# A change to a kernel

A Trainium2 kernel in raw Bass. Each change is traced through the code before it is run; then its result is given, and at the end why.

## The inputs

From the reference program:

~~~python
kernel_name = 'mk_adaln_d1_jaxref_r8_f4a0f6'
~~~

The reference program's inputs, by name, type and shape:

~~~text
L0_attn_x: float32 [2, 1024, 256]
L0_attn_Wq: float32 [256, 2048]
L0_attn_bq: float32 [2048]
L0_attn_Wk: float32 [256, 2048]
L0_attn_bk: float32 [2048]
L0_attn_Wv: float32 [256, 2048]
L0_attn_bv: float32 [2048]
L0_attn_Wo: float32 [2048, 256]
L0_attn_bo: float32 [256]
L0_ffn_wq_gate: int32 [704, 256]
L0_ffn_s_gate: float32 [704]
L0_ffn_wq_up: int32 [704, 256]
L0_ffn_s_up: float32 [704]
L0_ffn_wq_down: int32 [256, 704]
L0_ffn_s_down: float32 [256]
L0_c: float32 [2, 256]
L0_wmod: float32 [256, 1536]
~~~

## The kernel

This version passes the check below. Parts that the changes do not touch are left out, as marked.

~~~python
from contextlib import ExitStack
import numpy as np
import concourse.bass as bass
from concourse import mybir
F32 = mybir.dt.float32
F32R = mybir.dt.float32r
BF16 = mybir.dt.bfloat16
I32 = mybir.dt.int32
ALU = mybir.AluOpType
ACT = mybir.ActivationFunctionType
AX = mybir.AxisListType.X
P = 128
BATCH, SEQ, DIM = 2, 1024, 256
HEADS, DH = 16, 128
INNER = HEADS * DH
HID = 704
TOK = BATCH * SEQ
KT = DIM // P
NQ = SEQ // P
NTT = TOK // P
CH = 512
# ... lines 22 to 27 stand in the diff
EPS = 1e-5
SCALE = DH ** -0.5
WHOLE = 256.0
ZERO_POINT = 128.0
MASKED = -3.0e38
COL_BQ, COL_BK, COL_BV = 0, HEADS, 2 * HEADS
COL_C = 3 * HEADS
# ... lines 35 to 39 left out
MOD_SA, MOD_CA, MOD_SB, MOD_CB, MOD_GA, MOD_GB = (KT * j for j in range(6))
LATE_PAIRS = [(which, p) for p in range(HM // 2) for which in range(2)]
DOWN_PAIRS = HM // 2
GU = 8
# ... lines 44 to 54 left out
P_BLOCKS = 18
T_GROUPS = [(t + 4) // 4 for t in ORDER]
T_FIRST = [sum(T_GROUPS[:s]) for s in range(NQ)]
# ... lines 58 to 67 left out
VECTOR_PLAN = """max:0 turn:6.0- turn:7.0- turn:7.1- max:1 low:P0- add:K0+ max:2 turn:0.0 add:Q0+ low:P1- max:3
        sum:W00- turn:1.0 max:4 sum:W01- turn:1.1 turn:2.0 sum:W10- max:5 turn:3.0 sum:W11- add:K1+ turn:3.1
        turn:4.0 max:6 low:V0 add:Q1+ low:V1 max:7 turn:5.0 turn:5.1"""
# ... lines 71 to 139 left out
FIRST_QK = [("qk", 0, 1, 0), ("qk", 0, 0, 0), ("qk", 0, 1, 1), ("qk", 0, 0, 1)]
# ... lines 141 to 148 left out
class Span:
    def __init__(self, first, last, i=None):
# ... lines 151 to 158 left out
    def rank(self, piece, more=0):
        return self.count(RANK[piece] + more, PER_PASS[piece[0]])
    def bank(self, piece):
        return PIECE_AT[piece] % 2
# ... lines 163 to 173 left out
def build(nc, x, wq, bq, wk, bk, wv, bv, wo, bo, wq_gate, s_gate, wq_up, s_up, wq_down, s_down, c, wmod,
          cos, sin, out):
    with ExitStack() as ctx:
        def sem(name):
            return ctx.enter_context(nc.semaphore(name))
        base = (nc.sbuf_base + 31) // 32 * 32
        KB = 1024
        A_HTH, A_HTL, A_Y = 0, 16 * KB, 32 * KB
        A_QK, A_V, A_PT = 48 * KB, 80 * KB, 112 * KB
        A_W, A_ROPE, A_RAW, A_P, A_SMALL = 148 * KB, 172 * KB, 188 * KB, 194 * KB, 194 * KB + 512 * P_BLOCKS
        A_WO, A_O = A_W + 12 * KB, A_W + 16 * KB
        small_at = [A_SMALL]
        def at(name, offset, shape, dt):
            return nc.alloc_sbuf_tensor_at(name, shape, dt, offset=base + offset)
# ... lines 188 to 204 left out
        wo_lo = at("wo_lo", A_WO + 2 * KB, [P, 2, DIM], F32R)
        o_hi = at("o_hi", A_O, [P, 2, CH], F32R)
        o_lo = at("o_lo", A_O + 4 * KB, [P, 2, CH], F32R)
        cos_sb = at("cos_sb", A_ROPE, [P, SEQ], F32)
        sin_sb = at("sin_sb", A_ROPE + 4 * KB, [P, SEQ], F32)
        straight = at("straight", A_ROPE + 8 * KB, [P, 2, CH], F32)
        swapped = at("swapped", A_ROPE + 12 * KB, [P, 2, CH], F32)
        w_raw = at("w_raw", A_RAW, [P, 3, KT, 2 * DH], F32)
        wo_raw = at("wo_raw", A_RAW + 4 * KB, [P, 2, DIM], F32)
        probs = at("probs", A_P, [P, P_BLOCKS * P], F32)
        ident = small("ident", [P, P], F32)
# ... lines 216 to 233 left out
        x_in = at("x_in", A_QK, [P, NTT, DIM], F32)
        wmod_a = at("wmod_a", A_QK + 24 * KB, [P, KT, 4, DIM], F32)
        xn = at("xn", A_PT, [P, NTT, DIM], F32)
        h32 = at("h32", A_PT + 28 * KB, [P, 4, CH], F32)
        wmod_g = at("wmod_g", A_V + 8 * KB, [P, KT, 2, DIM], F32)
        wo_all = at("wo_all", A_Y, [P, HEADS, DIM], F32)
        straight_b = at("straight_b", A_V + 24 * KB, [P, 2, CH], F32)
        swapped_b = at("swapped_b", A_V + 28 * KB, [P, 2, CH], F32)
        b_rows = at("b_rows", A_P, [3 * HEADS, P], F32)
        c_rows = at("c_rows", A_P + 512, [BATCH * KT, P], F32)
        s_rows = at("s_rows", A_P + 1024, [SROWS, P], F32)
        bo_wide = at("bo_wide", A_P + 1536, [P, DIM], F32)
        x2 = at("x2", A_QK, [P, NTT, DIM], F32)
        int_main = [at("int_gate", A_HTH, [P, 4, DIM], I32), at("int_up", A_HTH + 8 * KB, [P, 4, DIM], I32)]
# ... lines 248 to 258 stand in the diff
        g_row = [at("ga_row", A_V + 22 * KB, [P, BATCH, DIM], F32), at("gb_row", A_QK + 22 * KB, [P, BATCH, DIM], F32)]
        xn2 = [at("xn2_0", A_HTL + 4 * KB, [P, 4, DIM], F32), at("xn2_1", A_HTL + 12 * KB, [P, 4, DIM], F32),
               at("xn2_2", A_V + 24 * KB, [P, 4, DIM], F32), at("xn2_3", A_V + 28 * KB, [P, 4, DIM], F32)]
        gu = [at("gu_a", A_ROPE + 11 * KB, [P, 2, CH], F32), at("gu_b", A_PT + 32 * KB, [P, 2, CH], F32)]
        gu_hi = at("gu_hi", A_PT, [P, GU, CH], F32R)
        gu_lo = at("gu_lo", A_PT + 2 * KB * GU, [P, GU, CH], F32R)
        tanh_g = at("tanh_g", A_P, [P, 2, CH], F32)
        silu_g = at("silu_g", A_P + 4 * KB, [P, 2, CH], F32)
        half_sgu = small("half_sgu", [P, HM], F32)
        half_sg = small("half_sg", [P, HM], F32)
        guess = small("guess", [P, NTT], I32)
# ... lines 270 to 274 left out
        wide = small("wide", [1, 1], I32)
        assert base + small_at[0] <= nc.sbuf_usable_end, (base + small_at[0], nc.sbuf_usable_end)
        ps_s = ctx.enter_context(nc.psum_tensor("ps_s", [P, 2, SEQ], F32))
        ps_t = ctx.enter_context(nc.psum_tensor("ps_t", [P, 2, CH], F32))
        ps_r = ctx.enter_context(nc.psum_tensor("ps_r", [P, 2, CH], F32))
# ... lines 280 to 333 left out
        ints_ready = [sem(f"int_{x}_ready") for x in ("gate", "up", "rest", "down")]
# ... lines 335 to 341 left out
        wf_ready = [sem(f"f_{x}_ready") for x in ("gate", "up", "rest", "down")]
        late_full = sem("late_full")
        late_ready = sem("late_ready")
        down_full = sem("down_full")
        down_ready = sem("down_ready")
        gate_made = sem("gate_made")
        up_made = sem("up_made")
        tanh_g_ready = sem("tanh_g_ready")
        gu_ready = sem("gu_ready")
        gu_hi_ready = sem("gu_hi_ready")
        gu_split = sem("gu_split")
# ... lines 353 to 369 left out
        def late_span(n):
            which, p = LATE_PAIRS[n]
            first = 2 * p * P
# ... lines 373 to 377 left out
        def gu_at(n, size):
            return gu[n % GU_F32 // 2][0:size, n % 2, :]
# ... lines 380 to 391 left out
        def _(sp):
            def load_w(j, n):
                if j == WO:
                    src = wo_t[:, bass.ds(n * 2, 2), :]
                else:
                    src = w_t[j][:, :, bass.ds(n * 2 * DH, 2 * DH)]
                sp.dma_start(w_buffers[j][0], src).then_inc(raw_ready[j], 16)
            def load_x(n):
                sp.dma_start(x_in[:, 4 * n:4 * n + 4, :], x_t[:, 4 * n:4 * n + 4, :]).then_inc(x_ready[n], 16)
            def load_mod(j, part, done):
                sp.dma_start(wmod_a[:, :, j, :], wmod_t[:, :, part, :]).then_inc(done, 16)
            sp.dma_start(c_rows[:, :], c.rearrange("b (k p) -> (b k) p", p=P)).then_inc(c_ready, 16)
# ... lines 404 to 414 left out
            sp.dma_start(cos_sb[:, :], cos).then_inc(tables_ready, 16)
            sp.dma_start(sin_sb[:, :], sin).then_inc(tables_ready, 16)
            load_w(WV, 0)
            def swap_halves(ps, piece):
                q = RANK[piece] % 2
                src, dst = rope_buffers(piece)
                sp.wait_ge(straight_ready, ps.rank(piece, 1))
                half = DH // 2
                for a, b in ((0, half), (half, 0)):
                    sp.dma_start(dst[a:a + half, q, :], src[b:b + half, q, :])\
                        .then_inc(first_swapped[RANK[piece]] if piece in FIRST_QK else swapped_ready[q], 16)
            def run(ps):
                for u in ps.units:
                    n = u // UNITS + 1
                    qk = [piece for what, _, piece in unit_plan(TENSOR_PLAN, u) if what == "make" and piece[0] == "qk"]
                    for piece in qk:
                        swap_halves(ps, piece)
                    if n < PAIRS and u % UNITS == 1:
                        for j, shared in ((WK, WK), (WQ, WQ), (WV, WO)):
                            sp.wait_ge(w_ready[shared], ps.passes(n))
                            load_w(j, ps.passes(n))
                    if n < PAIRS and u % UNITS == 2:
                        sp.wait_ge(w_ready[WV], ps.passes(n + 1))
                        load_w(WO, ps.passes(n))
            sp.wait_ge(zeroed, 1)
            for src, r0 in ((s_gate, 0), (s_up, HM)):
                sp.dma_start(s_rows[r0:r0 + HM - 1, :], src[0:(HM - 1) * P].rearrange("(m p) -> m p", p=P))\
                    .then_inc(s_rows_ready, 16)
                sp.dma_start(s_rows[r0 + HM - 1:r0 + HM, 0:HLAST],
                             src[(HM - 1) * P:HID].rearrange("(a p) -> a p", a=1)).then_inc(s_rows_ready, 16)
            sp.dma_start(s_rows[2 * HM:SROWS, :], s_down.rearrange("(k p) -> k p", p=P)).then_inc(s_rows_ready, 16)
            sp.dma_start(wo_all[:, :, :], wo_t).then_inc(wo_all_ready, 16)
            sp.dma_start(bo_wide[:, :], bo.rearrange("(a n) -> a n", a=1).broadcast_to([P, DIM]))\
# ... lines 448 to 452 left out
            for j, part in enumerate((2, 5)):
                sp.dma_start(wmod_g[:, :, j, :], wmod_t[:, :, part, :]).then_inc(wmod_b_ready, 16)
            sp.wait_ge(w_ready[WV], 1)
            load_w(WO, 0)
            run(Span(0, 1))
            with sp.Fori(0, LAST) as i:
                run(Span(1, 1 + UNITS, i))
            sp.wait_ge(piece_made, PIECE_AT[("qk", ALL_UNITS - 3, 0, 1)] + 1)
            for n, src in enumerate((wq_gate, wq_up)):
                sp.dma_start(int_main[n][:, :, :], src[0:4 * P, :].rearrange("(m p) d -> p m d", p=P))\
                    .then_inc(ints_ready[n], 16)
                sp.dma_start(int_rest[:, n, 0, :], src[4 * P:5 * P, :]).then_inc(ints_ready[2], 16)
                sp.dma_start(int_rest[0:HLAST, n, 1, :], src[5 * P:HID, :]).then_inc(ints_ready[2], 16)
# ... lines 466 to 472 stand in the diff
            sp.wait_ge(scores_ready, (ALL_UNITS - 1) * NQ)
            load_x2(0)
            load_x2(1)
            sp.wait_ge(scores_ready, ALL_UNITS * NQ)
            load_x2(2)
            load_x2(3)
            for first, size in OUT_TILES:
                sp.wait_ge(out_ready, first + size)
                sp.dma_start(out_t[:, first:first + size, :], y[:, first:first + size, :]).then_inc(stored, 16)
            sp.wait_ge(stored, 16 * len(OUT_TILES))
        @block.gpsimd
        def _(pool):
            pool.memset(s_rows[:, :], 0.0).then_inc(zeroed, 1)
            pool.memset(largest[:, :], 0.0).then_inc(largest_cleared, 1)
            pool.memset(ident[:, :], 0.0).then_inc(pool_chain, 1)
            pool.memset(mask_wide[:, :], 0.0).then_inc(pool_chain, 1)
            pool.wait_ge(pool_chain, 2)
            pool.affine_select(out=ident[:, :], in_=ident[:, :], compare_op=ALU.not_equal, fill=1.0, base=0,
# ... lines 491 to 493 left out
            def w_low(j, n):
                raw, hi, lo = w_buffers[j]
                pool.wait_ge(w_hi_ready[j], n + 1)
                pool.tensor_tensor(lo, raw, hi.bitcast(F32), ALU.subtract).then_inc(w_ready[j], 1)
# ... lines 498 to 503 left out
            def qk_low(ps, piece):
                _, unit, which, chunk = piece
                pool.wait_ge(qk_hi_ready, ps.rank(piece, 1))
                hi, lo = qk_at(unit % 2, which, chunk * CH, CH)
                pool.tensor_tensor(lo, rope_buffers(piece)[0][:, RANK[piece] % 2, :], hi.bitcast(F32), ALU.subtract)\
# ... lines 509 to 513 left out
            for n, piece in enumerate(FIRST_QK):
# ... lines 515 to 517 left out
            def run(ps):
                for what, x, piece in ps.work(POOL_PLAN):
                    if what == "rotate":
                        rotate(ps, piece)
                    elif what == "low":
# ... lines 523 to 529 left out
            def residual(n, half):
                part = (slice(None), slice(4 * n, 4 * n + 4), slice(None))
                if half == 0:
                    pool.wait_ge(x2_in_ready[n], 16)
                    pool.tensor_tensor(y[part], y[part], g_row[0][:, n // 2, None, :].broadcast_to([P, 4, DIM]), ALU.mult)\
                        .then_inc(pool_chain, 1)
                else:
                    pool.wait_ge(pool_chain, 3 + n)
                    pool.tensor_tensor(x2[part], x2[part], y[part], ALU.add).then_inc(x2_ready, 1)
            pool.wait_ge(g_ready, 1)
            pool.wait_ge(y_added, 1 + 4 * (ALL_UNITS - 2))
            for n in range(NCH // 2):
                residual(n, 0)
                residual(n, 1)
# ... lines 544 to 559 stand in the diff
                pool.tensor_tensor(hT_lo[part], h2_at(n), hT_hi[part].bitcast(F32), ALU.subtract).then_inc(h2_ready, 1)
            for n in range(len(LATE_PAIRS)):
                late_high(n)
            for n in range(DOWN_PAIRS):
                down_high(n)
            h2_low(0)
            h2_low(1)
            def residual_of(n, half):
                if half == 0:
# ... lines 569 to 575 stand in the diff
                    h2_low(LOW_AT[n])
# ... lines 577 to 584 stand in the diff
                raw, hi, _ = w_buffers[j]
                nc.scalar.activation(hi, raw, ACT.Copy).then_inc(w_hi_ready[j], 1)
            def qk_out(ps, piece):
                _, unit, which, _ = piece
                q = RANK[piece] % 2
                act.wait_ge(piece_made, ps.pieces(piece))
                if RANK[piece] >= 4:
# ... lines 592 to 595 left out
                nc.scalar.activation(rope_buffers(piece)[0][:, q, :], ps_r[:, ps.bank(piece), :], ACT.Identity, bias=bias,
                                     scale=SCALE if which == 0 else 1.0).then_inc(straight_ready, 1)
            def gate_out(ps, piece):
                act.wait_ge(piece_made, ps.pieces(piece))
                nc.scalar.activation(g_row[piece[1]][:, :, :],
                                     ps_r[:, ps.bank(piece), :].rearrange("p (b n) -> p b n", b=BATCH), ACT.Copy)\
                    .then_inc(g_ready, 1)
            def qk_high(ps, piece):
                _, unit, which, chunk = piece
                act.wait_ge(qk_sum, ps.rank(piece, 1))
                hi, _ = qk_at(unit % 2, which, chunk * CH, CH)
                nc.scalar.activation(hi, rope_buffers(piece)[0][:, RANK[piece] % 2, :], ACT.Copy).then_inc(qk_hi_ready, 1)
            def v_high(ps, piece):
                _, pb, j = piece
                act.wait_ge(piece_made, ps.pieces(piece))
                nc.scalar.activation(v_hi[:, pb % BATCH, 2 * j:2 * j + 2, :],
                                     ps_r[:, ps.bank(piece), :].rearrange("p (t n) -> p t n", t=2),
                                     ACT.Copy).then_inc(v_hi_ready, 1)
            def o_high(ps, piece):
                act.wait_ge(piece_made, ps.pieces(piece))
                nc.scalar.activation(o_hi[:, piece[2], :], ps_r[:, ps.bank(piece), :], ACT.Copy).then_inc(o_hi_ready, 1)
            def col_out(first, size, n):
                act.wait_ge(cols_turned, n)
                nc.scalar.activation(cols[:, first:first + size], ps_s[:, 0, COLS_BANK[n - 1]:COLS_BANK[n - 1] + size],
                                     ACT.Copy).then_inc(cols_ready, 1)
            def mod_out(n):
                act.wait_ge(mod_made, n + 1)
                first, last = ((MOD_SA, MOD_SB), (MOD_SB, MOD_GB + KT))[n]
                nc.scalar.activation(mod[:, first:last, :],
                                     ps_s[:, 1, CH * n:CH * n + (last - first) * BATCH].rearrange("p (j b) -> p j b", b=BATCH),
                                     ACT.Copy).then_inc(mod_ready, 1)
# ... lines 627 to 629 left out
            def h_out(n):
# ... lines 631 to 634 left out
                src, shift, gain = ps_t[:, n % 2, :], mod[:, k, b:b + 1], mod[:, KT + k, b:b + 1]
# ... lines 636 to 653 left out
            for n, piece in enumerate(FIRST_QK):
# ... lines 655 to 659 left out
            for n, piece in enumerate(FIRST_QK):
# ... lines 661 to 667 left out
            def turn_out(ps, u, step, j):
                k0, k1 = groups_of(ORDER[step])[j]
                act.wait_ge(turned, ps.groups(u, step, j + 1))
                nc.scalar.activation(
                    turned_at(ORDER[step], k0, k1)(pT_hi),
                    ps_t[:, (T_FIRST[step] + j) % 2, 0:(k1 - k0) * P].rearrange("p (k q) -> p k q", q=P),
                    ACT.Copy).then_inc(pT_hi_ready, 1)
            def exponentials(ps, u, step):
                t = ORDER[step]
                act.wait_ge(max_ready, ps.tiles(u, step + 1))
                if u * NQ + step >= 3:
                    act.wait_ge(turned, ps.groups(*divmod(u * NQ + step - 2, NQ)))
                nc.scalar.activation(probs[:, P_AT[step] * P:(P_AT[step] + t + 1) * P], ps_s[:, step % 2, 0:(t + 1) * P],
# ... lines 681 to 687 stand in the diff
                    nc.scalar.activation(f_rest[:, :, 0, :], int_rest[:, :, 0, :], ACT.Copy, bias=-ZERO_POINT)
                    ins = nc.scalar.activation(f_rest[0:HLAST, :, 1, :], int_rest[0:HLAST, :, 1, :], ACT.Copy, bias=-ZERO_POINT)
                else:
                    ins = nc.scalar.activation(f_down[:, :, :], int_down[:, :, :], ACT.Copy, bias=-ZERO_POINT)
                ins.then_inc(wf_ready[which], 1)
# ... lines 693 to 711 stand in the diff
                                     scale=rstd[:, t:t + 1]).then_inc(xn2_ready, 1)
            def h2_parts(n, src):
                k, b = n % KT, n // KT // 2
                shift, gain = mod[:, MOD_SB + k, b:b + 1], mod[:, MOD_CB + k, b:b + 1]
                nc.scalar.activation(h2_at(n), src, ACT.Identity, bias=shift, scale=gain)
                nc.scalar.activation(hT_hi[:, k, n // KT * CH:n // KT * CH + CH], src, ACT.Identity, bias=shift,
                                     scale=gain).then_inc(h2_hi_ready, 1)
            def h_piece_out(ps, piece):
                act.wait_ge(piece_made, ps.pieces(piece))
                h2_parts(piece[1], ps_r[:, ps.bank(piece), :])
# ... lines 722 to 725 left out
            def gate_tanh(n):
                m = n % HM
                size = P if m < HM - 1 else HLAST
                act.wait_ge(gate_made, n + 1)
                if n >= 2:
                    act.wait_ge(gu_ready, n - 1)
                nc.scalar.activation(tanh_g[0:size, n % 2, :], ps_s[0:size, n % 2, 0:CH], ACT.Tanh,
                                     scale=half_sg[0:size, m:m + 1])\
                    .then_inc(tanh_g_ready, 1)
            def gu_high(n):
                m = n % HM
                size = P if m < HM - 1 else HLAST
                act.wait_ge(gu_ready, n + 1)
                if n >= GU:
                    act.wait_ge(down_made, (n - GU) // HM * 2 + 2)
                nc.scalar.activation(gu_hi[0:size, n % GU, :], gu_at(n, size), ACT.Copy).then_inc(gu_hi_ready, 1)
# ... lines 742 to 784 left out
        def _(dve):
# ... lines 786 to 815 left out
            def normalise(src, dst, tiles, done):
                for t in tiles:
                    ins = nc.vector.tensor_scalar(dst(t), src[:, t, :], mv[:, t, 0:1], rstd[:, t:t + 1],
                                                  ALU.subtract, ALU.mult)
                    if t % 4 == 3:
                        ins.then_inc(done, 1)
# ... lines 822 to 845 left out
            def v_low(ps, piece):
                _, pb, j = piece
                dve.wait_ge(v_hi_ready, ps.rank(piece, 1))
                part = (slice(None), pb % BATCH, slice(2 * j, 2 * j + 2), slice(None))
                nc.vector.tensor_tensor(v_lo[part], ps_r[:, ps.bank(piece), :].rearrange("p (t n) -> p t n", t=2),
                                        v_hi[part].bitcast(F32), ALU.subtract).then_inc(v_ready, 1)
            def o_low(ps, piece):
                chunk = piece[2]
                dve.wait_ge(o_hi_ready, ps.rank(piece, 1))
                nc.vector.tensor_tensor(o_lo[:, chunk, :], ps_r[:, ps.bank(piece), :], o_hi[:, chunk, :].bitcast(F32),
                                        ALU.subtract).then_inc(o_ready, 1)
# ... lines 857 to 860 left out
            def first_low(n):
                _, unit, which, chunk = FIRST_QK[n]
                dve.wait_ge(qk_hi_ready, n + 1)
                hi, lo = qk_at(unit % 2, which, chunk * CH, CH)
# ... lines 865 to 890 left out
            nc.vector.tensor_copy(y[:, 1:NTT, :], y[:, 0, None, :].broadcast_to([P, NTT - 1, DIM])).then_inc(y_added, 1)
# ... lines 892 to 904 left out
            def turn_low(ps, u, step, j):
# ... lines 906 to 908 left out
                nc.vector.tensor_tensor(
                    turned_at(t, k0, k1)(pT_lo),
                    ps_t[:, (T_FIRST[step] + j) % 2, 0:(k1 - k0) * P].rearrange("p (k q) -> p k q", q=P),
                    turned_at(t, k0, k1)(pT_hi).bitcast(F32), ALU.subtract).then_inc(pT_ready, 1)
            def wo_add(ps, piece):
                _, u, chunk, j = piece
# ... lines 915 to 937 left out
            def x2_roots(n):
                part = slice(4 * n, 4 * n + 4)
                root_of = guess[:, part].bitcast(F32)
                link(nc.vector.tensor_scalar(guess[:, part], var[:, part].bitcast(I32), 1, None, ALU.arith_shift_right))
# ... lines 942 to 949 left out
            def row_max(ps, u, step):
# ... lines 951 to 954 left out
                rows = ps_s[:, step % 2, 0:n_keys]
                nc.vector.tensor_tensor_reduce(rows, rows, mask_wide[:, SEQ - n_keys:SEQ], -1.0, -MASKED, ALU.add, ALU.min,
                                               accum_out=neg_max[:, t:t + 1]).then_inc(max_ready, 1)
            def weights_max(which):
# ... lines 959 to 963 left out
                elif which == 2:
                    nc.vector.tensor_reduce(largest_rest[:, :], f_rest[:, :, 0, :], AX, ALU.max, apply_absolute_value=True)
                    nc.vector.tensor_reduce(largest_last[0:HLAST, :], f_rest[0:HLAST, :, 1, :], AX, ALU.max,
                                            apply_absolute_value=True)
                else:
                    link(nc.vector.tensor_reduce(largest[:, 6:7], f_down[:, :, :].rearrange("p k h -> p (k h)"), AX, ALU.max,
                                                 apply_absolute_value=True))
                    nc.vector.tensor_reduce(largest_of[:, :], largest[:, :], AX, ALU.max).then_inc(largest_ready, 1)
            def weights_width(ps, piece):
                dve.wait_ge(piece_made, ps.pieces(piece))
                link(nc.vector.tensor_reduce(largest_all[:, :], ps_r[0:1, ps.bank(piece), 0:P], AX, ALU.max))
                nc.vector.tensor_scalar(wide[:, :], largest_all[:, :], WHOLE, None, ALU.is_gt).then_inc(wide_ready, 1)
            def gate_times_up(n):
                m = n % HM
                size = P if m < HM - 1 else HLAST
# ... lines 979 to 988 stand in the diff
                if what == "max":
                    row_max(ps, x, *piece)
                elif what == "largest":
                    weights_max(*piece)
                elif what == "turn":
                    turn_low(ps, x, *piece)
# ... lines 995 to 1011 left out
            def finish(first, size, src):
                part = (slice(None), slice(first, first + size), slice(None))
                link(nc.vector.tensor_tensor(src, src, g_row[1][:, first // NQ, None, :].broadcast_to([P, size, DIM]), ALU.mult))
                ins = nc.vector.tensor_tensor(y[part], src, x2[part], ALU.add)
                ins.then_inc(out_ready, size)
            for n in range(HM, NCH * HM):
# ... lines 1018 to 1023 left out
                if m in (2, 3):
# ... lines 1025 to 1027 left out
                    finish(2 * j, 2, ps_r[:, j % 2, :].rearrange("p (t n) -> p t n", t=2))
            for j in range(4):
                dve.wait_ge(down_made, (NCH - 1) * 2 + j + 1)
                finish(NTT - 4 + j, 1, (ps_r, ps_t)[j // 2][:, j % 2, None, 0:DIM])
        @block.tensor
        def _(pe):
# ... lines 1034 to 1038 left out
            def two(out, stationary, moving, first, last):
                (shi, slo), (mhi, mlo) = stationary, moving
                nc.tensor.matmul(out, shi, mhi, start=first, stop=False)
                if mlo is None:
                    return nc.tensor.matmul(out, slo, mhi, start=False, stop=last)
                return nc.tensor.matmul(out, shi, mlo, start=False, stop=last)
            def wait_bank(ps, piece):
# ... lines 1046 to 1056 left out
                elif old[0] == "late":
                    pe.wait_ge(late_full, old[1] + 1)
                elif old[0] == "down":
                    pe.wait_ge(down_full, old[1] + 1)
# ... lines 1061 to 1068 left out
            def h_at(k, first, size):
                return hT_hi[:, k, first:first + size], hT_lo[:, k, first:first + size]
            def make(ps, piece):
                wait_bank(ps, piece)
                dst = ps_r[:, ps.bank(piece), :]
                if piece[0] == "qk":
                    _, u, which, chunk = piece
                    if u % UNITS == 0 and chunk == 0:
                        pe.wait_ge(w_ready[which], ps.passes(u // UNITS + 1))
                    for k in range(KT):
                        ins = three(dst, w_at(which, k, u % 2 * DH, DH),
                                    h_at(k, unit_batch(u) * SEQ + chunk * CH, CH), k == 0, k == KT - 1)
                elif piece[0] == "v":
                    _, pb, j = piece
                    if pb % BATCH == 0 and j == 0:
                        pe.wait_ge(w_ready[WV], ps.passes(pb // BATCH + 1))
                    for s in range(2):
                        for k in range(KT):
                            ins = three(dst[:, s * 2 * DH:s * 2 * DH + 2 * DH],
                                        h_at(k, pb % BATCH * SEQ + (2 * j + s) * P, P), w_at(WV, k, 0, 2 * DH),
                                        k == 0, k == KT - 1)
                elif piece[0] == "pv":
                    _, u, chunk = piece
# ... lines 1092 to 1097 left out
                    for k in range(n_keys):
                        q0 = max(0, k - 4 * chunk) * P
                        slot, col = (k, 0) if chunk == 0 else (8 - k, q0)
                        ins = three(dst[:, q0:CH], (v_hi[:, b, k, d0:d0 + DH], v_lo[:, b, k, d0:d0 + DH]),
                                    (pT_hi[:, slot, col:col + CH - q0], pT_lo[:, slot, col:col + CH - q0]),
                                    k == 0, k == n_keys - 1)
                elif piece[0] == "late":
                    which, first, size = late_span(piece[1])
                    pe.wait_ge(wf_ready[which if first < 4 * P else 2], 1)
                    for k in range(KT):
                        for h0 in range(0, size, P):
                            rows = min(P, size - h0)
                            ins = nc.tensor.transpose(dst[:, k * size + h0:k * size + h0 + rows],
                                                      f_at(which, (first + h0) // P)[0:rows, k * P:k * P + P],
                                                      ident[0:rows, 0:rows])
# ... lines 1113 to 1122 stand in the diff
                elif piece[0] == "h":
                    k, chunk = piece[1] % KT, piece[1] // KT
                    pe.wait_ge(xn2_ready, 4 * chunk + 4)
                    for t in range(4):
                        ins = nc.tensor.transpose(dst[:, t * P:t * P + P], xn2[chunk][:, t, k * P:k * P + P], ident[:, :])
                elif piece[0] == "gate":
                    pe.wait_ge(gates_ready, 1)
                    for b in range(BATCH):
                        for k in range(KT):
                            column = mod[:, (MOD_GA, MOD_GB)[piece[1]] + k, b:b + 1]
                            ins = nc.tensor.matmul(dst[:, b * DIM + k * P:b * DIM + k * P + P],
                                                   column.broadcast_to([P, P]), ident[:, :], start=True, stop=True)
                else:
                    _, u, chunk, j = piece
# ... lines 1137 to 1140 left out
                    for s in range(2):
                        q0 = (2 * j + s) * P
                        ins = three(dst[:, s * DIM:s * DIM + DIM],
# ... lines 1144 to 1146 left out
            def scores(ps, u, step):
# ... lines 1148 to 1158 left out
                for k0 in range(0, (t + 1) * P, CH):
                    size = min(CH, (t + 1) * P - k0)
                    ins = three(ps_s[:, step % 2, k0:k0 + size], q, qk_at(u % 2, 1, k0, size), True, True)
                ins.then_inc(scores_ready, 1)
            def turn(ps, u, step, j):
# ... lines 1164 to 1167 left out
                bank = (T_FIRST[step] + j) % 2
                if u * T_UNIT + T_FIRST[step] + j >= 2:
                    pe.wait_ge(pT_ready, ps.groups(u, step, j - 1))
                for k in range(k0, k1):
                    at_ = (k if t < 4 else k0 + k1 - 1 - k) - k0
# ... lines 1173 to 1179 left out
            def modulation(n):
                for j in ((0, 1), (2, 3, 4, 5))[n]:
                    for k in range(KT):
                        for kk in range(KT):
                            at_ = CH * n + (KT * (j - 2 * n) + k) * BATCH
                            src = wmod_a[:, kk, j, k * P:k * P + P] if j < 4 else wmod_g[:, kk, j - 4, k * P:k * P + P]
# ... lines 1186 to 1195 left out
            def turn_tokens(tile, bank, ready, n, done):
# ... lines 1197 to 1201 left out
                ins.then_inc(done, 1)
# ... lines 1203 to 1219 left out
            for h in range(HEADS):
                ins = nc.tensor.matmul(ps_s[:, 0, CH:CH + DIM], cols[:, COL_BV + h:COL_BV + h + 1].broadcast_to([P, P]),
# ... lines 1222 to 1246 left out
            def turn_xn2(n):
# ... lines 1248 to 1251 left out
                for t in range(4):
                    ins = nc.tensor.transpose(ps_t[:, n % 2, t * P:t * P + P], xn2[chunk][:, t, k * P:k * P + P], ident[:, :])
                ins.then_inc(xn2_turned, 1)
            def down(n, j, wide_weights):
                pe.wait_ge(gu_split, n * HM + HM)
                if n == 0:
                    pe.wait_ge(y_added, 1 + 4 * ALL_UNITS)
                    pe.wait_ge(h2_hi_ready, GROUPS4 // 2)
                else:
                    pe.wait_ge(out_ready, 4 * n - 2 + 2 * j)
                for s in range(2):
                    for m in range(HM):
# ... lines 1264 to 1280 stand in the diff
                    pe.wait_ge(late_ready, n // 2 * 2 + 2)
                if n < 2:
# ... lines 1283 to 1299 stand in the diff
                    if what == "ffn":
                        gate_up(*piece, wide_weights)
                    else:
                        do(ending, what, x, piece)
                for n in range(HM, NCH * HM):
                    chunk, m = divmod(n, HM)
                    gate_up(n, wide_weights)
                    for j in TURN_AT.get(n, ()):
                        turn_xn2(j)
                    if m in (2, 3):
                        if n == HM + 2:
                            pe.wait_ge(down_ready, DOWN_PAIRS)
                        down(chunk - 1, m - 2, wide_weights)
                pe.wait_ge(out_ready, NTT - 4)
                pe.wait_ge(h2_hi_ready, GROUPS4)
                outs = [ps[:, j, 0:DIM] for ps in (ps_r, ps_t) for j in range(2)]
                for m in range(HM):
                    pe.wait_ge(gu_split, (NCH - 1) * HM + m + 1)
                    for t in range(4):
                        ins = down_part(outs[t], t, NCH - 1, m, wide_weights)
# ... lines 1320 to 1336 left out
def kernel(**inputs):
# ... lines 1338 to 1342 left out
    for name, a in [(n, inputs[n]) for n in INPUTS] + [("rotary_cos", cos), ("rotary_sin", sin)]:
        a = np.ascontiguousarray(a)
        arrays[f"in_{name}"] = a
        args.append(nc.dram_tensor(f"in_{name}", a.shape, mybir.dt.from_np(a.dtype), kind="ExternalInput").ap())
# ... lines 1347 to 1350 left out
~~~

## The check

Each version is built for the chip and then run in the instruction-level simulator with its race detector on. The run must end, and the outputs must be finite and agree with the reference within bounds. A version can fail by a data race, a semaphore race, a deadlock, NaN or inf, wrong values, a read of memory that it has not written, or a refusal by the build. The simulator fills memory that was never written with NaN and refuses most reads of bytes that still belong to an earlier tile. The race detector takes semaphore waits and drains, with what follows from them, as order. Queue order serves between TensorE's matmuls and transposes, except in the row-tile case below; on another engine it does not order a compute instruction's write after an earlier compute instruction's read, whatever the distance. It also counts as data races, when nothing orders them, two engines on one PSUM bank and 32-partition quadrant, reads included; two matmuls from different row tiles of one tiling mode into one bank and quadrant; and two Pool instructions in which different Q7 cores both read or both write the same 16 partitions, the cores being counted from each operand's start partition. A wait on an engine's compute instruction covers its earlier compute instructions. Most reads of SBUF or PSUM bytes last written under another tensor's name are refused, padding included.

## Change 1, to the kernel above

~~~diff
--- before.py
+++ after.py
@@ -22,6 +22,7 @@
 NCH = TOK // CH
 HM = (HID + P - 1) // P
 HLAST = HID - (HM - 1) * P
+FULL = HM - 1
 PAIRS = HEADS // 2
 UNITS = 2 * BATCH
 TILES = UNITS * NQ
@@ -248,11 +249,19 @@
         f_main = [at("f_gate", A_HTH, [P, 4, DIM], F32), at("f_up", A_HTH + 8 * KB, [P, 4, DIM], F32)]
         int_rest = at("int_rest", A_HTL, [P, 2, HM - 4, DIM], I32)
         f_rest = at("f_rest", A_HTL, [P, 2, HM - 4, DIM], F32)
-        int_down = at("int_down", A_RAW, [P, KT, HID], I32)
-        f_down = at("f_down", A_RAW, [P, KT, HID], F32)
-        wg_hi = [at("gate_hi", A_ROPE, [P, KT, HID], F32R), at("up_hi", A_ROPE + 5632, [P, KT, HID], F32R)]
-        wg_full = [at("gate_full", A_V, [P, KT, HID], F32), at("up_full", A_V + 16 * KB, [P, KT, HID], F32)]
+        int_down = at("int_down", A_RAW, [P, KT, HM * P], I32)
+        f_down = at("f_down", A_RAW, [P, KT, HM * P], F32)
+        wg_hi = at("wg_hi", A_ROPE, [P, KT, 2 * HID], F32R)
+        wg_full = [at("gate_full", A_V, [P, KT, HM * P], F32), at("up_full", A_V + 16 * KB, [P, KT, FULL * P], F32)]
         wd_hi = at("wd_hi", A_W, [P, HM, DIM], F32R)
+        def late_parts(which, first, size):
+            if which == 0:
+                return [(wg_full[0][:, :, first:first + size], wg_hi[:, :, first:first + size], 0, size)]
+            main = min(size, FULL * P - first)
+            parts = [(wg_full[1][:, :, first:first + main], wg_hi[:, :, HM * P + first:HM * P + first + main], 0, main)]
+            if main < size:
+                parts.append((wg_full[0][:, :, HID:HM * P], wg_hi[:, :, HID:HM * P], main, size))
+            return parts
         wd_full = at("wd_full", A_QK + 16 * KB, [P, HM, DIM], F32)
         h2_32 = [at("h2_32a", A_HTH + 4 * KB, [P, 2, CH], F32), at("h2_32b", A_HTH + 12 * KB, [P, 2, CH], F32),
                  at("h2_32c", A_V + 8 * KB, [P, 2, CH], F32), at("h2_32d", A_V + 12 * KB, [P, 2, CH], F32)]
@@ -466,7 +475,9 @@
             run(Span(ALL_UNITS - 3, ALL_UNITS - 2))
             for j in range(4):
                 sp.wait_ge(w_ready[j], PAIRS)
-            sp.dma_start(int_down[:, :, :], wq_down.rearrange("(k p) h -> p k h", p=P)).then_inc(ints_ready[3], 16)
+            down_src = wq_down.rearrange("(k p) h -> p k h", p=P)
+            sp.dma_start(int_down[:, :, 0:HID], down_src).then_inc(ints_ready[3], 16)
+            sp.dma_start(int_down[:, :, HID:HM * P], down_src[:, :, FULL * P:HID]).then_inc(ints_ready[3], 16)
             run(Span(ALL_UNITS - 2, ALL_UNITS - 1))
             def load_x2(n):
                 sp.dma_start(x2[:, 4 * n:4 * n + 4, :], x_t[:, 4 * n:4 * n + 4, :]).then_inc(x2_in_ready[n], 16)
@@ -544,16 +555,12 @@
             def late_high(n):
                 which, first, size = late_span(n)
                 pool.wait_ge(late_full, n + 1)
-                pool.tensor_copy(wg_hi[which][:, :, first:first + size], wg_full[which][:, :, first:first + size])\
-                    .then_inc(late_ready, 1)
+                for full, hi, _, _ in late_parts(which, first, size):
+                    ins = pool.tensor_copy(hi, full)
+                ins.then_inc(late_ready, 1)
             def down_high(n):
                 pool.wait_ge(down_full, n + 1)
-                if n < DOWN_PAIRS - 1:
-                    ins = pool.tensor_copy(wd_hi[:, 2 * n:2 * n + 2, :], wd_full[:, 2 * n:2 * n + 2, :])
-                else:
-                    pool.tensor_copy(wd_hi[:, 2 * n, :], wd_full[:, 2 * n, :])
-                    ins = pool.tensor_copy(wd_hi[0:HLAST, 2 * n + 1, :], wd_full[0:HLAST, 2 * n + 1, :])
-                ins.then_inc(down_ready, 1)
+                pool.tensor_copy(wd_hi[:, 2 * n:2 * n + 2, :], wd_full[:, 2 * n:2 * n + 2, :]).then_inc(down_ready, 1)
             def h2_low(n):
                 pool.wait_ge(h2_hi_ready, n + 1)
                 part = (slice(None), n % KT, slice(n // KT * CH, n // KT * CH + CH))
@@ -569,7 +576,7 @@
                     pool.wait_ge(y_added, 1 + 4 * (ALL_UNITS - 1) + 2 * (n - 1))
                 residual(n, half)
             for n in range(NCH * HM):
-                size = P if n % HM < HM - 1 else HLAST
+                size = P if n % HM < FULL else HLAST
                 for part in RESIDUAL_AT.get(n, ()):
                     residual_of(*part)
                 if n in LOW_AT:
@@ -577,8 +584,14 @@
                 if n in PAUSE_AT:
                     pool.wait_ge(rstd2_ready, PAUSE_AT[n] + 1)
                 pool.wait_ge(gu_hi_ready, n + 1)
-                pool.tensor_tensor(gu_lo[0:size, n % GU, :], gu_at(n, size), gu_hi[0:size, n % GU, :].bitcast(F32),
-                                   ALU.subtract).then_inc(gu_split, 1)
+                low = gu_lo[:, n % GU, :]
+                if size == HLAST:
+                    low = gu_hi[HLAST:P, n % GU, :]
+                    pool.wait_ge(gu_split, n)
+                pool.tensor_tensor(low, gu_at(n, size), gu_hi[0:size, n % GU, :].bitcast(F32), ALU.subtract)\
+                    .then_inc(gu_split, 1)
+                if size == HLAST:
+                    pool.wait_ge(gu_split, n + 1)
         @block.scalar
         def _(act):
             def w_high(j):
@@ -681,7 +694,7 @@
                                      ACT.Exp, bias=neg_max[:, t:t + 1], scale=-1.0,
                                      accum_out=row_sum[:, u % 2, t:t + 1]).then_inc(exp_ready, 1)
             def to_float(which):
-                act.wait_ge(ints_ready[which], 64 if which == 2 else 16)
+                act.wait_ge(ints_ready[which], (16, 16, 64, 32)[which])
                 if which < 2:
                     ins = nc.scalar.activation(f_main[which][:, :, :], int_main[which][:, :, :], ACT.Copy, bias=-ZERO_POINT)
                 elif which == 2:
@@ -693,19 +706,15 @@
             def late_out(ps, piece):
                 which, first, size = late_span(piece[1])
                 act.wait_ge(piece_made, ps.pieces(piece))
-                nc.scalar.activation(wg_full[which][:, :, first:first + size],
-                                     ps_r[:, ps.bank(piece), 0:KT * size].rearrange("p (k h) -> p k h", k=KT), ACT.Copy)\
-                    .then_inc(late_full, 1)
+                src = ps_r[:, ps.bank(piece), 0:KT * size].rearrange("p (k h) -> p k h", k=KT)
+                for full, _, h0, h1 in late_parts(which, first, size):
+                    ins = nc.scalar.activation(full, src[:, :, h0:h1], ACT.Copy)
+                ins.then_inc(late_full, 1)
             def down_out(ps, piece):
                 n, bank = piece[1], ps.bank(piece)
                 act.wait_ge(piece_made, ps.pieces(piece))
-                if n < DOWN_PAIRS - 1:
-                    ins = nc.scalar.activation(wd_full[:, 2 * n:2 * n + 2, :],
-                                               ps_r[:, bank, :].rearrange("p (m d) -> p m d", m=2), ACT.Copy)
-                else:
-                    nc.scalar.activation(wd_full[:, 2 * n, :], ps_r[:, bank, 0:DIM], ACT.Copy)
-                    ins = nc.scalar.activation(wd_full[0:HLAST, 2 * n + 1, :], ps_r[0:HLAST, bank, DIM:2 * DIM], ACT.Copy)
-                ins.then_inc(down_full, 1)
+                nc.scalar.activation(wd_full[:, 2 * n:2 * n + 2, :],
+                                     ps_r[:, bank, :].rearrange("p (m d) -> p m d", m=2), ACT.Copy).then_inc(down_full, 1)
             def normal(t):
                 act.wait_ge(rstd2_ready, t // 4 + 1)
                 nc.scalar.activation(xn2[t // 4][:, t % 4, :], x2[:, t, :], ACT.Identity, bias=shift_x2[:, t:t + 1],
@@ -979,10 +988,13 @@
                 dve.wait_ge(tanh_g_ready, n + 1)
                 link(nc.vector.scalar_tensor_tensor(silu_g[0:size, n % 2, :], tanh_g[0:size, n % 2, :], 1.0,
                                                     ps_s[0:size, n % 2, 0:CH], ALU.add, ALU.mult))
-                dve.wait_ge(up_made, n + 1)
+                up = ps_s[HLAST:P, n % 2, 0:CH]
+                if m < FULL:
+                    dve.wait_ge(up_made, n // HM * FULL + m + 1)
+                    up = ps_s[:, n % 2, CH:2 * CH]
                 if n >= GU_F32:
                     dve.wait_ge(gu_split, n - GU_F32 + 1)
-                nc.vector.scalar_tensor_tensor(gu_at(n, size), ps_s[0:size, n % 2, CH:2 * CH],
+                nc.vector.scalar_tensor_tensor(gu_at(n, size), up,
                                                half_sgu[0:size, m:m + 1], silu_g[0:size, n % 2, :], ALU.mult, ALU.mult)\
                     .then_inc(gu_ready, 1)
             def do(ps, what, x, piece):
@@ -1113,10 +1125,9 @@
                 elif piece[0] == "down":
                     pe.wait_ge(wf_ready[3], 1)
                     for m in (2 * piece[1], 2 * piece[1] + 1):
-                        size = P if m < HM - 1 else HLAST
                         for k in range(KT):
                             at_ = m % 2 * DIM + k * P
-                            ins = nc.tensor.transpose(dst[0:size, at_:at_ + P], f_down[:, k, m * P:m * P + size], ident[:, :])
+                            ins = nc.tensor.transpose(dst[:, at_:at_ + P], f_down[:, k, m * P:m * P + P], ident[:, :])
                 elif piece[0] == "width":
                     pe.wait_ge(largest_ready, 1)
                     ins = nc.tensor.transpose(dst[0:1, 0:P], largest_of[:, :], ident[:, :])
@@ -1264,17 +1275,19 @@
                         ins = down_part(ps_r[:, j, s * DIM:s * DIM + DIM], 2 * j + s, n, m, wide_weights)
                 ins.then_inc(down_made, 1)
             def down_part(out, t, chunk, m, wide_weights):
-                size = P if m < HM - 1 else HLAST
-                slot = (chunk * HM + m) % GU
-                hi, lo = gu_hi[0:size, slot, t * P:t * P + P], gu_lo[0:size, slot, t * P:t * P + P]
+                slot, at_ = (chunk * HM + m) % GU, t * P
+                hi, lo = gu_hi[:, slot, at_:at_ + P], gu_lo[:, slot, at_:at_ + P]
                 if wide_weights:
-                    weights = wd_full[0:size, m, :]
-                    nc.tensor.matmul(out, hi.bitcast(F32), weights, start=m == 0, stop=False)
-                    return nc.tensor.matmul(out, lo.bitcast(F32), weights, start=False, stop=m == HM - 1)
-                return two(out, (hi, lo), (wd_hi[0:size, m, :], None), m == 0, m == HM - 1)
+                    weights = wd_full[:, m, :]
+                    ins = nc.tensor.matmul(out, hi.bitcast(F32), weights, start=m == 0, stop=m == FULL)
+                    if m < FULL:
+                        ins = nc.tensor.matmul(out, lo.bitcast(F32), weights, start=False, stop=False)
+                    return ins
+                if m == FULL:
+                    return nc.tensor.matmul(out, hi, wd_hi[:, m, :], start=False, stop=True)
+                return two(out, (hi, lo), (wd_hi[:, m, :], None), m == 0, False)
             def gate_up(n, wide_weights):
                 chunk, m = divmod(n, HM)
-                size = P if m < HM - 1 else HLAST
                 if m == 0:
                     pe.wait_ge(h2_ready, chunk * KT + KT)
                 if n < HM:
@@ -1283,17 +1296,24 @@
                     pe.wait_ge(exp_ready, (ALL_UNITS - 1) * NQ + 7 + n)
                 else:
                     pe.wait_ge(gu_ready, n - 1)
-                for which, done in enumerate((gate_made, up_made)):
+                if m < FULL:
+                    for which, done in enumerate((gate_made, up_made)):
+                        for k in range(KT):
+                            ins = gate_up_part(ps_s[:, n % 2, which * CH:which * CH + CH], chunk, k,
+                                               (wg_full[which][:, k, m * P:m * P + P],
+                                                wg_hi[:, k, (which * HM + m) * P:(which * HM + m) * P + P]), wide_weights)
+                        ins.then_inc(done, 1)
+                else:
                     for k in range(KT):
-                        dst = ps_s[0:size, n % 2, which * CH:which * CH + CH]
-                        hi, lo = h_at(k, chunk * CH, CH)
-                        if wide_weights:
-                            weights = wg_full[which][:, k, m * P:m * P + size]
-                            nc.tensor.matmul(dst, weights, hi.bitcast(F32), start=k == 0, stop=False)
-                            ins = nc.tensor.matmul(dst, weights, lo.bitcast(F32), start=False, stop=k == KT - 1)
-                        else:
-                            ins = two(dst, (wg_hi[which][:, k, m * P:m * P + size], None), (hi, lo), k == 0, k == KT - 1)
-                    ins.then_inc(done, 1)
+                        ins = gate_up_part(ps_s[:, n % 2, 0:CH], chunk, k,
+                                           (wg_full[0][:, k, m * P:m * P + P], wg_hi[:, k, m * P:m * P + P]), wide_weights)
+                    ins.then_inc(gate_made, 1)
+            def gate_up_part(dst, chunk, k, weights, wide_weights):
+                hi, lo = h_at(k, chunk * CH, CH)
+                if wide_weights:
+                    nc.tensor.matmul(dst, weights[0], hi.bitcast(F32), start=k == 0, stop=False)
+                    return nc.tensor.matmul(dst, weights[0], lo.bitcast(F32), start=False, stop=k == KT - 1)
+                return two(dst, (weights[1], None), (hi, lo), k == 0, k == KT - 1)
             def chunks(wide_weights):
                 ending = Span(ALL_UNITS, ALL_UNITS + 1)
                 for what, x, piece in ending.work(TENSOR_PLAN):
~~~

### Trace

1. The hunks in order.
- `FULL = 5`, since HM = 6 and HLAST = 704 − 640 = 64.
- `int_down` and `f_down` grow to [P, 2, 768]. `wg_hi` becomes one [P, 2, 1408] tensor. `gate_full` is 768 wide and `up_full` 640. `late_parts` is new.
- SP loads `int_down` with two DMAs on `ints_ready[3]`.
- Pool: `late_high` loops over parts, `down_high` copies all rows, and the low part of m = 5 goes to `gu_hi[64:128]` between two `gu_split` waits.
- ACT: `to_float` waits 32 for down. `late_out` loops over parts, and `down_out` copies all rows.
- DVE reads `up` from `ps_s[64:128, n%2, 0:512]` at m = 5, and the `up_made` count changes.
- PE: down transposes are 128 wide, `down_part` issues one matmul at m = 5, and `gate_up` makes one output of both tails at m = 5.

2. Footprints. `int_down` takes 2·768·4 = 6144 bytes, exactly the 6 KB from A_RAW (188 KB) to A_P (194 KB). `w_raw` also spans 3·2·256·4 = 6144, so the region has the same old tenant, awaited by `sp.wait_ge(w_ready[j], PAIRS)` for all four j. `wg_hi` takes 2·1408·4 = 11264 bytes and ends where `gu_a` starts (11 KB). `gate_full` takes 6144 bytes, below `h2_32c` at A_V + 8 KB. `up_full` takes 5120 bytes and ends at A_V + 21 KB, below `ga_row` at 22 KB. No new live overlap appears.

3. Are all `wg` columns written? The transpose code puts column h of half k at `dst[k*size + h]`, and the view `"p (k h)"` matches. Gate parts write 0:256, 256:512 and 512:704. Up parts write `up_full` 0:256, 256:512 and 512:640, where the last has main = min(192, 640 − 512) = 128. The other 64 columns go to `gate_full[704:768]`. In `wg_hi` the up part starts at 768 and ends at 768 + 640 = 1408. Full and hi agree, and no column is left out.

4. Does PE wait for them? With `n // 2 * 2 + 2`, n = 0 waits for 2, n = 2 for 4, and n = 4 and 5 for 6. The sixth `late_ready` is the second Pool copy of late 5, and its wait covers the earlier copies. Pool waited for `late_full` 6, which ACT's second copy gives. The `wide_weights` path reading `wg_full` is covered by the same chain.

5. Is the old data gone when the interleaved `wg_hi` is written? Late 0 now touches bytes 0..1024 (cos) and 5632..6656 (sin). Late 1 touches 3072..4096 (cos) and 8704..9728 (straight). Earlier, sin and straight were first touched by late 1, so sin is overwritten one copy sooner. Pool runs its whole rope plan before this loop, and `qk_low` waits `qk_hi_ready`, which follows `qk_sum`, so rotations precede the lows. The place of the late pieces in the tensor plan is in lines left out; no printed line shows a reader of sin later than this.
For `gate_full`, late 0 already overwrites whole 1 KB stretches low in A_V. The extra 512 bytes come with late 4 and 5, later still.

6. Down weights. The first DMA fills 0:704 and the second fills 704:768 from source 640:704. Both finish at 32, and `to_float(3)` waits `(16, 16, 64, 32)[3]` = 32, the full sum of two DMAs; no intermediate value is waited for. Columns 640:768 hold the tail twice. The m = 5 transpose therefore gives rows 0..63 and an equal copy in rows 64..127. `wd_full[:, 5]` and `wd_hi[:, 5]` are written in all 128 rows. The duplicate cannot change the absolute maximum in `largest`.

7. `gate_up` at m = 5: the stationary operand is columns 640:768, gate tail then up tail, so `ps_s[0:64]` holds gate and `ps_s[64:128]` holds up, in one bank. The tanh waits `gate_made` n + 1, which still rises once per n. `up_made` rises five times per chunk: n = 0 waits 1, n = 4 waits 5, n = 6 waits 6, n = 22 waits 3·5 + 4 + 1 = 20, the last value. At m = 5 DVE has `tanh_g_ready` n + 1, which follows the single output group.
Is there a bank conflict? ACT reads the bank before DVE does, and PE's next use at n + 2 waits `gu_ready` n + 1, given by the second DVE op of n. PE at n + 1 writes the other half of `ps_s`. No pair is left unordered.

8. Is the DVE operand legal? in0 is PSUM from partition 64, while silu, scalar and out start at 0. The Trainium skill's Vector page makes the hang depend on two SBUF tensor inputs in different quadrants; here only one tensor input is in SBUF, and the scalar shares its quadrant. A VectorE instruction may take one PSUM tensor input, which holds. Lane i pairs up row i with gate row i and scale row i, which is the right arithmetic.

9. The low half. `low = gu_hi[HLAST:P, n % GU, :]` is written by Pool from inputs at partition 0. Cores 0–3 write partitions 64–127, which cores 4–7 write in other instructions. The Trainium skill's GPSIMD page says program order does not order the cores. Before it, `pool.wait_ge(gu_split, n)` (5, 11, 17, 23) waits for the preceding subtract and everything earlier. After it, `pool.wait_ge(gu_split, n + 1)` holds the next instruction. Only Pool raises `gu_split`, one per n, so neither wait can hang.
Could a `residual_of` or `h2_low` fall in the same iteration, before the subtract? The wait at n would not cover it, and core 4 of that instruction would write partitions 64–79 beside core 0. `RESIDUAL_AT` and `LOW_AT` stand in lines left out, so whether 5, 11, 17 or 23 is a key cannot be settled. This stays a risk without a printed line behind it.

10. Reuse of `gu_hi` slots. n = 5 uses slot 5; n = 13 reuses it, and ACT waits `down_made` (13 − 8)//6·2 + 2 = 2, both down passes of chunk 0. Those waited `gu_split` 6, so Pool's write and PE's read come first. For n = 11 (slot 3, old n = 3) ACT waits 2, and Pool follows through `gu_hi_ready` 12. n = 17 (slot 1, old n = 9) waits 4, and n = 23 (slot 7, old n = 15) waits 6. ACT writes rows 0:64 and Pool rows 64:128, both under the name `gu_hi`. PE's `gu_split` wait covers both, as Pool waited for ACT.

11. `down_part`: m = 0 starts, m = 1..4 accumulate, and m = 5 is one K = 128 matmul with stop: hi·w + lo·w through the duplicated rows. Contraction over 128 rows includes no unwritten byte. In `gate_up_part`, `two(dst, (w, None), (hi, lo), ...)` takes the `shi, mlo` branch, as `mlo` is not None. Both sums equal the earlier ones. The 64-row matmuls are gone, so no new row tile arises.

12. Weighing. Space, counts, layout and banks all close. The riskiest new access is Pool's write to `gu_hi[64:128]`, closed against its loop neighbours by the `gu_split` waits at n and n + 1 and against slot reuse by `down_made`. What remains is the unseen placement of residual and low work at n = 5, 11, 17 and 23, which would give a Pool race. The forecast is a pass, with that race as the main alternative.

Verdict before the run: it passes the check (chance of passing: 72 in 100).

### Result

The version passed the check. It also gave the right result on a Trainium2 chip.

## Why change 1 passed

A near version failed with a data race:

~~~text
RaceCondition: Serialization hazard (Pool instruction with Q7 core 4 writing SBUF partitions 64-79 then Pool instruction with Q7 core 0 writing SBUF partitions 64-79): the earlier instruction is Pool instruction #444 and engine Pool is only synchronized with Pool instructions through #441 when the current instruction issues; two Q7 cores both reading, or both writing, the same 16 SBUF partitions at the same time can corrupt data and hang the Pool engine (seen on trn2 hardware). Make the Pool engine wait for the earlier instruction's completion before it issues the current one.
Earlier instruction:
[cut]
~~~

From that version to this one:

~~~diff
--- before.py
+++ after.py
@@ -585,7 +585,12 @@
                     pool.wait_ge(rstd2_ready, PAUSE_AT[n] + 1)
                 pool.wait_ge(gu_hi_ready, n + 1)
-                low = gu_lo[:, n % GU, :] if size == P else gu_hi[HLAST:P, n % GU, :]
+                low = gu_lo[:, n % GU, :]
+                if size == HLAST:
+                    low = gu_hi[HLAST:P, n % GU, :]
+                    pool.wait_ge(gu_split, n)
                 pool.tensor_tensor(low, gu_at(n, size), gu_hi[0:size, n % GU, :].bitcast(F32), ALU.subtract)\
                     .then_inc(gu_split, 1)
+                if size == HLAST:
+                    pool.wait_ge(gu_split, n + 1)
         @block.scalar
         def _(act):
~~~

Only the tail trips, where `size == HLAST`, move Pool's output to `low = gu_hi[HLAST:P, n % GU, :]`. Its start partition is 64, so core 0 writes partitions 64-79. A full-height Pool subtract starts at partition 0 and has core 4 write that range. The deciding rule comes from the message: two cores writing the same 16 partitions must be separated by a completion wait. The GPSIMD page agrees that Pool program order is no barrier between cores.

The near version chose the same output, but its last wait was on `gu_hi_ready`, which shows ACT's progress. The message has core 4's write in Pool instruction #444, with Pool synchronized only through #441. The earlier instruction is likely the preceding iteration's subtract; its text is cut. `pool.wait_ge(gu_split, n)` now demands that subtract's completion, n being 5, 11, 17 and 23. `pool.wait_ge(gu_split, n + 1)` guards the opposite order, core 0 and then core 4; a version lacking only that line was not run.

Before the change the tail wrote `gu_lo[0:size, ...]` from partition 0, so core numbers matched. Reuse of `gu_hi` slots is held by ACT's wait on `down_made`.

The trace in hindsight. The forecast was right. Step 9 decided it: it named core 0 against core 4 on partitions 64–79 and both `gu_split` waits, the pair of cores in the near version's message. Its open doubt, residual or low work placed inside a tail iteration before the subtract, rested on the left-out `RESIDUAL_AT` and `LOW_AT`; the pass shows that no such collision was reported. Step 5 leaned on the left-out tensor plan and step 3 on the left-out end of `late_span`. The recounted wait values, 2, 2, 4 and 6 for `down_made`, and 20 for the last `up_made`, hold.

To carry over. When a Pool instruction's output moves to a different start partition, check that a completion wait separates it from the Pool instructions before and after it whose other cores write the same 16 partitions.
